# A change to a kernel

A Trainium2 kernel in Tile for eight cores. Each change is traced through the code before it is run; then its result is given, and at the end why.

## The reference

~~~python
import numpy as np
import jax
import jax.numpy as jnp
def _softmax(x, axis=-1):
    return jax.nn.softmax(x, axis=axis)
def _gelu(x):
    return jax.nn.gelu(x, approximate=True)
def _silu(x):
    return jax.nn.silu(x)
def _sigmoid(x):
    return jax.nn.sigmoid(x)
def _layernorm(x, axis=-1, eps=1e-5):
    m = jnp.mean(x, axis=axis, keepdims=True)
    v = jnp.var(x, axis=axis, keepdims=True)
    return (x - m) / jnp.sqrt(v + eps)
def _scatter_add(tgt, idx, src, axis=0):
    return tgt.at[idx].add(src)
def _segment_sum(src, seg, n):
    return jax.ops.segment_sum(src, seg, n)
kernel_name = 'mk_conv_preact_d1_conv_nchw256_61aab5'
def setup_float32(seed: int = 0):
    np.random.seed(seed)
    _w = jnp.asarray
    def _rec_inputs():
        import jax
        import jax.numpy as jnp
        _gk = jax.random.key(0)
        x = -0.0002928 + 1 * jax.random.normal(jax.random.fold_in(_gk, 1), (4, 256, 64, 64), jnp.float32)
        return x
    x = _rec_inputs()
    def _L0_conv_setup():
        import jax, jax.numpy as jnp
        import numpy as np
        B, C, H, W = (4, 256, 64, 64)
        CQ = C // 4
        key = jax.random.key(0)
        k1, k2, k3, k4, k5 = jax.random.split(key, 5)
        x = jax.random.normal(k1, (B, C, H, W), dtype=jnp.float32)
        Wq = jax.random.normal(k2, (CQ, C), dtype=jnp.float32) * (1.0 / np.sqrt(C))
        Wk = jax.random.normal(k3, (CQ, C), dtype=jnp.float32) * (1.0 / np.sqrt(C))
        Wv = jax.random.normal(k4, (C, C), dtype=jnp.float32) * (1.0 / np.sqrt(C))
        gamma = jax.random.normal(k5, (1,), dtype=jnp.float32)
        return {'x': x, 'Wq': Wq, 'Wk': Wk, 'Wv': Wv, 'gamma': gamma}
    _L0_conv_all = _L0_conv_setup()
    _L0_conv_in = {k: v for k, v in _L0_conv_all.items() if k in ('Wq', 'Wk', 'Wv', 'gamma', )}
    del _L0_conv_all
    return {
        "x": x,
        "L0_conv_Wq": _L0_conv_in["Wq"],
        "L0_conv_Wk": _L0_conv_in["Wk"],
        "L0_conv_Wv": _L0_conv_in["Wv"],
        "L0_conv_gamma": _L0_conv_in["gamma"],
    }
def reference_float32(x, L0_conv_Wq, L0_conv_Wk, L0_conv_Wv, L0_conv_gamma):
    import jax
    import jax.numpy as jnp
    def _L0_conv_ref(x, Wq, Wk, Wv, gamma):
        import jax, jax.numpy as jnp
        import numpy as np
        B, C, H, W = (4, 256, 64, 64)
        CQ = C // 4
        size = x.shape
        xf = x.reshape(size[0], size[1], -1)
        f = jnp.einsum('qc,bcn->bqn', Wq, xf)
        g = jnp.einsum('qc,bcn->bqn', Wk, xf)
        h = jnp.einsum('vc,bcn->bvn', Wv, xf)
        scores = jnp.einsum('bqn,bqm->bnm', f, g)
        beta = jax.nn.softmax(scores, axis=1)
        o = jnp.einsum('bvn,bnm->bvm', h, beta)
        out = gamma[0] * o + xf
        return out.reshape(size)
    def _gn(v, G=32, eps=1e-5):
        B_, C_, H_, W_ = v.shape
        g = v.reshape(B_, G, C_ // G, H_, W_)
        m = jnp.mean(g, axis=(2, 3, 4), keepdims=True)
        s = jnp.var(g, axis=(2, 3, 4), keepdims=True)
        return ((g - m) / jnp.sqrt(s + eps)).reshape(v.shape)
    def _ln_c(v, eps=1e-6):
        m = jnp.mean(v, axis=1, keepdims=True)
        s = jnp.var(v, axis=1, keepdims=True)
        return (v - m) / jnp.sqrt(s + eps)
    def _ln_t(v, eps=1e-5):
        m = jnp.mean(v, axis=-1, keepdims=True)
        s = jnp.var(v, axis=-1, keepdims=True)
        return (v - m) / jnp.sqrt(s + eps)
    def _to_tokens(v):
        B_, C_, H_, W_ = v.shape
        return v.reshape(B_, C_, H_ * W_).transpose(0, 2, 1)
    def _from_tokens(t, like):
        B_, C_, H_, W_ = like.shape
        return t.transpose(0, 2, 1).reshape(B_, C_, H_, W_)
    x = x + _L0_conv_ref(_gn(x), L0_conv_Wq, L0_conv_Wk, L0_conv_Wv, L0_conv_gamma)
    return x
_drawn_inputs = setup_float32
def setup_float32(seed=0):
    import zlib
    import numpy as np
    out = dict(_drawn_inputs(seed))
    spreads = {}
    factors = {}
    for name, (base, spread) in spreads.items():
        noise = np.random.default_rng([zlib.crc32(name.encode()), seed]).standard_normal(out[name].shape)
        drawn = base * np.exp(spread * noise) if base else spread * noise
        out[name] = jnp.asarray(drawn.astype(out[name].dtype))
    for name, factor in factors.items():
        out[name] = (out[name] * factor).astype(out[name].dtype)
    return out
def setup_inputs():
    return {k: jnp.asarray(v).astype(jnp.bfloat16) for k, v in setup_float32(0).items()}
def reference(**inputs):
    out = reference_float32(**{k: v.astype(jnp.float32) for k, v in inputs.items()})
    return jax.tree.map(lambda v: v.astype(jnp.bfloat16), out)
~~~

## The kernel

This version passes the check below.

~~~python
import concourse.bass as bass
from concourse import mybir
from concourse.libnrt import PhysicalAddress, get_dma_mask_from_physical, logical_to_physical_core_id
from concourse.kernels.custom_comms.mesh import tile_mesh_allgather_device
from concourse.masks import make_identity
BF16 = mybir.dt.bfloat16
F32 = mybir.dt.float32
ACTF = mybir.ActivationFunctionType
ALU = mybir.AluOpType
ET = mybir.EngineType
C, N, CQ, HALF, W = 256, 4096, 64, 2048, 256
NCH = N // 128
NBLK = HALF // W
NQ = NCH // 4
SHIFT = -60.0
BN = (0, 1, 2, 3, 7)
NBN = len(BN)
GRAM = (4, 5, 6)
GROUP = [list(range(8))]
DLIMIT = 2.0 ** 100
def input_shard_spec():
    return {"x": (("core_a", "core_b"), None, None, None)}
def kernel(tc, ins, outs):
    nc = tc.nc
    x = ins["x"]
    out = outs[0]
    xf = x.rearrange("o (k p) h w -> (o p) k (h w)", p=128)
    outv = out.rearrange("b (k p) h w -> b p k (h w)", p=128)
    with (
        tc.sbuf_pool(name="big", bufs=1) as big,
        tc.sbuf_pool(name="pp", bufs=3) as ppool,
        tc.sbuf_pool(name="work", bufs=2) as work,
        tc.sbuf_pool(name="rdp", bufs=3) as rdp,
        tc.psum_pool(name="ps", bufs=1) as ps,
    ):
        recv = [big.tile([128, 7, 2, W], BF16, name=f"recv{b}") for b in range(NBLK - 1)]
        outt = [big.tile([128, 2, W], BF16, name=f"outt{b}") for b in range(NBLK - 1)]
        recl = [[big.tile([128, n, W], BF16, name=f"recl{t}{n}") for n in (3, 4)] for t in range(2)]
        outl = [big.tile([128, W], BF16, name=f"outl{t}") for t in range(2)]
        xs = big.tile([128, 2, N], BF16, name="xs")
        xm = big.tile([128, 2, HALF], BF16, name="xm")
        tres = big.tile([128, 2, HALF], F32, name="tres")
        xT = big.tile([128, NCH, 2, 130], BF16, name="xT")
        f2 = big.tile([128, NCH // 2, 128], BF16, name="f2")
        wv32 = big.tile([128, 2, C], F32, name="wv32")
        g2 = big.tile([128, 512], BF16, name="g2")
        gt = big.tile([128, 3, W], BF16, name="gt")
        gx = big.tile([128, 3, W], BF16, name="gx")
        wqk = big.tile([128, C], BF16, name="wqk")
        wv = big.tile([128, 2, C], BF16, name="wv")
        w32 = big.tile([128, 2, 4, CQ], BF16, name="w32")
        wb = big.tile([128, 2, 4, CQ], BF16, name="wb")
        wvb = big.tile([128, 2, C], BF16, name="wvb")
        ident = big.tile([128, 128], BF16, name="ident")
        ones = big.tile([128, 512], BF16, name="ones")
        bd = big.tile([128, 16, 8], F32, name="bd")
        bdc = big.tile([128, 128], F32, name="bdc")
        gam = big.tile([128, 1], BF16, name="gam")
        junk = [big.tile([128, 128], F32, name=f"junk{k}") for k in range(2)]
        st = big.tile([128, 2, NBN, 6], F32, name="st")
        mv = big.tile([128, 2, 2], F32, name="mv")
        nb = big.tile([128, 2], F32, name="nb")
        chk = big.tile([128, NBLK], F32, name="chk")
        okj = big.tile([128, NBLK], F32, name="okj")
        okc = big.tile([128, 1], F32, name="okc")
        every = big.tile([128, 8, 1], F32, name="every")
        ones32 = big.tile([128, 1], F32, name="ones32")
        fsum = big.tile([1, 1], F32, name="fsum")
        bad = big.tile([1, 1], mybir.dt.int32, name="bad")
        e2 = big.tile([128, 2, 2], F32, name="e2")
        gsb = big.tile([128, 2, 2], F32, name="gsb")
        m2 = big.tile([128, 2], F32, name="m2")
        vg = big.tile([128, 2], F32, name="vg")
        a = big.tile([128, 2], F32, name="a")
        ga = big.tile([128, 2], F32, name="ga")
        a1 = big.tile([128, 2], F32, name="a1")
        bb = big.tile([128, 2], F32, name="bb")
        nm = big.tile([128, 2, 3], BF16, name="nm")
        nhalf = big.tile([128, 2], F32, name="nhalf")
        bias = big.tile([128, 2], F32, name="bias")
        cst = big.tile([128, 2], F32, name="cst")
        for q in range(8):
            nc.sync.dma_start(out=xs[:, :, q * 512:(q + 1) * 512], in_=xf[:, :, q * 512:(q + 1) * 512])
            if q == 1:
                nc.scalar.dma_start(out=wqk[0:CQ, :], in_=ins["L0_conv_Wq"][:, :])
                nc.scalar.dma_start(out=wqk[CQ:128, :], in_=ins["L0_conv_Wk"][:, :])
        pid = nc.sync.partition_id()
        moff = nc.sync.snap((pid % 2) * HALF)
        nc.sync.dma_start(out=xm[:, :, 0:512], in_=xf[:, :, bass.ds(moff, 512)])
        nc.sync.dma_start(out=wv[:], in_=ins["L0_conv_Wv"].rearrange("(t p) c -> p t c", p=128))
        nc.sync.dma_start(out=gam[:], in_=ins["L0_conv_gamma"].rearrange("(o g) -> o g", o=1).to_broadcast([128, 1]))
        nc.sync.dma_start(out=xm[:, :, 512:HALF], in_=xf[:, :, bass.ds(moff + 512, HALF - 512)])
        nc.vector.memset(ones[:], 1.0)
        make_identity(nc, ident[:])
        nc.vector.memset(xT[:, :, :, 128:129], 1.0)
        nc.gpsimd.memset(bd[:], 1.0 / (8 * N))
        nc.gpsimd.affine_select(out=bd[:], in_=bd[:], compare_op=ALU.is_ge, fill=0.0, base=0,
                                pattern=[[-8, 16], [0, 8]], channel_multiplier=1)
        nc.gpsimd.affine_select(out=bd[:], in_=bd[:], compare_op=ALU.is_ge, fill=0.0, base=7,
                                pattern=[[8, 16], [0, 8]], channel_multiplier=-1)
        nc.gpsimd.tensor_scalar(bdc[:], bd[:].rearrange("p g e -> p (g e)"), 512.0 * NBN, None, ALU.mult)
        nc.gpsimd.memset(nhalf[:], -0.5)
        nc.gpsimd.memset(ones32[:], 1.0)
        with tc.manual_schedule(engines={ET.PE, ET.Activation, ET.DVE}):
            wu_n = [0]
            def warm(n, bank=7):
                wu_n[0] += 1
                wu = ps.tile([128, 512], F32, name=f"wu{wu_n[0]}", offset=bank * 2048)
                for i in range(n):
                    nc.tensor.matmul(wu[:], ones[:, 0:128], ones[:], start=True, stop=True)
            warm(5)
            G = [ps.tile([128, 129], F32, name=f"G{k}", offset=(4 + k) * 2048) for k in range(2)]
            def gram(q):
                for i in range(4):
                    for k in range(2):
                        ch = 4 * q + i
                        nc.tensor.matmul(G[k][:], xT[:, ch, k, 0:128], xT[:, ch, k, 0:129],
                                         start=(ch == 4 * GRAM[0]), stop=(ch == 4 * GRAM[-1] + 3))
            def transposes(q, bank, i0=0, i1=4):
                tx = ps.tile([128, i1 - i0, 2, 128], BF16, name=f"tx{q}_{i0}", offset=bank * 2048)
                for i in range(i0, i1):
                    for k in range(2):
                        ch = 4 * q + i
                        nc.tensor.transpose(tx[:, i - i0, k, :], xs[:, k, ch * 128:(ch + 1) * 128], ident[:])
                return tx
            def xt_evac(q, tx, i0, i1, eng):
                (nc.scalar.copy if eng == "a" else nc.vector.tensor_copy)(xT[:, 4 * q + i0:4 * q + i1, :, 0:128], tx[:])
            def stats(i):
                for k in range(2):
                    nc.vector.bn_stats(st[:, k, i, :], xs[:, k, BN[i] * 512:(BN[i] + 1) * 512])
            for i in range(NBN - 1):
                stats(i)
            tx0 = transposes(0, 0)
            xt_evac(0, tx0, 0, 4, "a")
            tx1 = transposes(1, 1)
            xt_evac(1, tx1, 0, 4, "a")
            tx2 = transposes(2, 2)
            tw = ps.tile([128, 2, 128], BF16, name="tw", offset=6 * 2048)
            for k in range(2):
                nc.tensor.transpose(tw[:, k, :], wqk[:, k * 128:(k + 1) * 128], ident[:])
            for k in range(2):
                nc.scalar.copy(w32[:, k, :, :].rearrange("p (h d) c -> p h d c", d=2),
                               tw[:, k, :].rearrange("p (h o c) -> p h o c", h=2, o=1).to_broadcast([128, 2, 2, CQ]))
            tx3 = transposes(3, 3)
            tx4 = transposes(4, 7)
            xt_evac(4, tx4, 0, 4, "a")
            tx5 = transposes(5, 0)
            xt_evac(5, tx5, 0, 4, "a")
            tx6 = [transposes(6, 1, 0, 2), transposes(6, 6, 2, 4)]
            xt_evac(6, tx6[0], 0, 2, "a")
            xt_evac(6, tx6[1], 2, 4, "v")
            gram(4)
            stats(NBN - 1)
            gram(5)
            gram(6)
            xt_evac(2, tx2, 0, 4, "a")
            warm(2, 0)
            gs = ps.tile([128, 2, 2], F32, name="gs", offset=6 * 2048)
            for k in range(2):
                nc.vector.bn_aggr(mv[:, k, :], st[:, k, :, :])
            for k in range(2):
                nc.vector.scalar_tensor_tensor(mv[:, k, 1:2], mv[:, k, 0:1], mv[:, k, 0:1], mv[:, k, 1:2], ALU.mult, ALU.add)
            for k in range(2):
                nc.scalar.copy(e2[:, 1 - k, 0:1], G[1 - k][:, 128:129])
                nc.vector.scalar_tensor_tensor(junk[k][:], G[k][:, 0:128], 1.0, ident[:], ALU.mult, ALU.mult, accum_out=e2[:, k, 1:2])
            nc.tensor.matmul(gs[:], bdc[:], mv[:], start=True, stop=False)
            nc.tensor.matmul(gs[:], bd[:].rearrange("p g e -> p (g e)"), e2[:], start=False, stop=True)
            tx7 = transposes(7, 2)
            tv = ps.tile([128, 2, 2, 128], BF16, name="tv", offset=0)
            for k in range(2):
                for t in range(2):
                    nc.tensor.transpose(tv[:, k, t, :], wv[:, t, k * 128:(k + 1) * 128], ident[:])
            warm(3, 1)
            nc.scalar.activation(m2[:], gs[:, :, 0], ACTF.Square)
            nc.vector.scalar_tensor_tensor(vg[:], gs[:, :, 1], 1e-5, m2[:], ALU.add, ALU.subtract)
            xt_evac(3, tx3, 0, 4, "a")
            xt_evac(7, tx7, 0, 4, "a")
            nc.scalar.copy(wv32[:], tv[:].rearrange("p k t c -> p k (t c)"))
            nc.vector.tensor_copy(gsb[:], gs[:])
            nc.vector.tensor_scalar(nb[:], mv[:, :, 0], -512.0 * NBN / N, None, ALU.mult)
            nc.gpsimd.tensor_tensor(a[:], vg[:], nhalf[:], ALU.pow)
            mg = gsb[:, :, 0]
            nc.vector.tensor_scalar(nm[:, :, 0], mg, -1.0, None, ALU.mult)
            nc.vector.scalar_tensor_tensor(nm[:, :, 2], e2[:, :, 0], -1.0 / N, nb[:], ALU.mult, ALU.add)
            nc.vector.scalar_tensor_tensor(nm[:, :, 1], mg, -1.0, nm[:, :, 0], ALU.mult, ALU.subtract)
            for h in range(2):
                for k in range(2):
                    nc.vector.tensor_scalar(wb[:, k, 2 * h:2 * h + 2, :], w32[:, k, 2 * h:2 * h + 2, :], a[:, k:k + 1], None, ALU.mult)
            pj_n = [0]
            def pjtile():
                bank = (4, 5, 6, 7, 5, 4, 6, 6, 7)[pj_n[0]]
                pj_n[0] += 1
                return ps.tile([128, 512], F32, name=f"pj{pj_n[0]}", offset=bank * 2048)
            def mm_f(grp, pj=None, r0=0, r1=4):
                pj = pjtile() if pj is None else pj
                xg = [xs[:, k, grp * 1024:(grp + 1) * 1024].rearrange("p (r j c) -> p r j c", j=2, c=128) for k in range(2)]
                for k in range(2):
                    for j in range(2):
                        nc.tensor.matmul(pj[64 * j:64 * j + 64, r0 * 128:r1 * 128], wb[:, k, j, :], xg[k][:, r0:r1, j, :],
                                         start=(k == 0), stop=(k == 1), skip_group_check=True)
                return pj
            def mm_g(c0, c1, pj):
                for k in range(2):
                    for j in range(2):
                        nc.tensor.matmul(pj[64 * j:64 * j + 64, c0:c1], wb[:, k, 2 + j, :], xm[:, k, c0:c1],
                                         start=(k == 0), stop=(k == 1), skip_group_check=True)
            def proj_g(i0, i1):
                pj = pjtile()
                for i in range(i0, i1):
                    for k in range(2):
                        for j in range(2):
                            c0 = (2 * i + 2 + j) * W
                            nc.tensor.matmul(pj[64 * j:64 * j + 64, (i - i0) * W:(i - i0 + 1) * W], wb[:, k, 2 + j, :], xm[:, k, c0:c0 + W],
                                             start=(k == 0), stop=(k == 1), skip_group_check=True)
                evac(gt[:, i0:i1, :].rearrange("p i m -> p (i m)"), pj[:, 0:(i1 - i0) * W], bias[:, 1:2], "v")
                for j in range(2):
                    nc.sync.dma_start(out=gx[64 * j:64 * j + 64, i0:i1, :], in_=gt[64 - 64 * j:128 - 64 * j, i0:i1, :])
            def g_cols(j, b, c0=0, c1=W):
                if b < 2:
                    return g2[64 * j:64 * j + 64, b * W + c0:b * W + c1]
                src = gt if b % 2 == j else gx
                return src[64 * j:64 * j + 64, b // 2 - 1, c0:c1]
            def mm_bias(w, cols):
                for j in range(2):
                    terms = [(k, c) for c in cols for k in range(2)]
                    for n, (k, c) in enumerate(terms):
                        nc.tensor.matmul(bp[64 * j:64 * j + 64, w:w + 1], wb[:, k, 2 * w + j, :], nm[:, k, c:c + 1],
                                         start=(n == 0), stop=(n == len(terms) - 1), skip_group_check=True)
            def evac(dst, src, b, eng):
                if eng == "a":
                    nc.scalar.activation(dst, src, ACTF.Identity, bias=b)
                else:
                    nc.vector.tensor_scalar(dst, src, b, None, ALU.add)
            def f_cols(grp, lo=0, hi=4):
                return f2[:, 4 * grp + lo:4 * grp + hi, :].rearrange("p r c -> p (r c)")
            def proj_f(grp, eng):
                evac(f_cols(grp), mm_f(grp)[:], bias[:, 0:1], eng)
            bp = ps.tile([128, 2], F32, name="bp", offset=3 * 2048)
            pf = mm_f(0, r1=2)
            mm_bias(0, (2,))
            mm_bias(1, (0, 1))
            pg = pjtile()
            mm_g(0, W, pg)
            nc.vector.tensor_copy(bias[:], bp[:])
            evac(f_cols(0, 0, 2), pf[:, 0:256], bias[:, 0:1], "a")
            evac(g2[:, 0:W], pg[:, 0:W], bias[:, 1:2], "v")
            pf1 = mm_f(0, pjtile(), r0=2)
            evac(f_cols(0, 2, 4), pf1[:, 256:512], bias[:, 0:1], "a")
            pf2 = mm_f(1)
            def vconst1():
                nc.vector.tensor_scalar(ga[:], a[:], gam[:, 0:1], None, ALU.mult)
                nc.vector.tensor_scalar(a1[:], a[:], 1.0, None, ALU.add)
                nc.vector.scalar_tensor_tensor(bb[:], mg, -1.0, a[:], ALU.mult, ALU.mult)
                for k in range(2):
                    nc.vector.tensor_scalar(wvb[:, k, :], wv32[:, k, :], ga[:, k:k + 1], None, ALU.mult)
            def vconst2():
                cp = ps.tile([128, 2, 2], F32, name="cp", offset=7 * 2048)
                for t in range(2):
                    for k in range(2):
                        nc.tensor.matmul(cp[:, t, :], wvb[:, k, t * 128:(t + 1) * 128], nm[:, k, 0:2], start=(k == 0), stop=(k == 1))
                nc.vector.tensor_add(cst[:], cp[:, :, 0], bb[:])
                nc.vector.tensor_add(cst[:], cp[:, :, 1], cst[:])
                for k in range(2):
                    nc.gpsimd.tensor_scalar(tres[:, k, :], xm[:, k, :], a1[:, k:k + 1], cst[:, k:k + 1], ALU.mult, ALU.add)
            steps = [(b, q) for b in range(NBLK) for q in range(NQ)]
            ptile = {}
            accs = {}
            tree = {}
            def scores(s):
                b, q = steps[s]
                S = ps.tile([128, 2, 2, W], F32, name=f"S{s}", offset=(s % 2) * 4096)
                for i in range(2):
                    for j in range(2):
                        ch = 4 * q + 2 * i + j
                        nc.tensor.matmul(S[:, j, i, :], f2[64 * j:64 * j + 64, ch // 2, :],
                                         g_cols(j, b), start=True, stop=True)
                if s % 2 == 0:
                    ptile[s // 2] = ppool.tile([128, 2, 2, 2, W], BF16, name="P")
                nc.scalar.activation(ptile[s // 2][:, s % 2, :, :, :], S[:], ACTF.Exp, bias=SHIFT)
            def sums(s):
                b, q = steps[s]
                if q % 2 == 0:
                    return
                P = ptile[s // 2]
                u = work.tile([128, 2, 2, W], BF16, name="u1", bufs=3)
                nc.vector.tensor_add(u[:], P[:, 0, :, :, :], P[:, 1, :, :, :])
                if b == NBLK - 1:
                    tree[("l", q // 2)] = u
                    if q == 5:
                        l2 = work.tile([128, 2, 2, W], BF16, name="u2")
                        nc.vector.tensor_add(l2[:], tree[("l", 0)][:], tree[("l", 1)][:])
                        l3 = work.tile([128, 2, 2, W], BF16, name="u3")
                        nc.vector.tensor_add(l3[:], l2[:], u[:])
                        tree["last"] = [l3]
                    if q == 7:
                        tree["last"].append(u)
                        for fn in late:
                            fn()
                    return
                if q % 4 == 1:
                    tree[1] = u
                else:
                    u2 = work.tile([128, 2, 2, W], BF16, name="u2")
                    nc.vector.tensor_add(u2[:], tree[1][:], u[:])
                    if q == 3:
                        tree[2] = u2
                    else:
                        tree[("u4", b)] = fold(tree[2], u2)
            def fold(p, r):
                u3 = work.tile([128, 2, 2, W], BF16, name="u3")
                nc.vector.tensor_add(u3[:], p[:], r[:])
                u4 = work.tile([128, 2, W], BF16, name="u4")
                nc.vector.tensor_add(u4[:], u3[:, 0, :, :], u3[:, 1, :, :])
                u5 = work.tile([128, W], BF16, name="u5")
                nc.vector.tensor_add(u5[:], u4[:, 0, :], u4[:, 1, :])
                return u5
            def pv(s, ks=(0, 1)):
                b, q = steps[s]
                if q == 0:
                    accs[b] = [ps.tile([128, 2, W], F32, name=f"acc{b}_{j}", offset=(4 + 2 * (b % 2) + j) * 2048)
                               for j in range(2)]
                P = ptile[s // 2]
                for jj in range(2):
                    for i in range(2):
                        ch = 4 * q + 2 * i + jj
                        for k in ks:
                            for j in range(2):
                                nc.tensor.matmul(accs[b][j][:, k, :], xT[64 * j:64 * j + 64, ch, k, 0:128],
                                                 P[64 * j:64 * j + 64, s % 2, jj, i, :],
                                                 start=(ch == 0 and k == 0), stop=(ch == NCH - 1), skip_group_check=True)
            def check(b, d, rd):
                j = work.tile([128, W], F32, name="cj")
                nc.vector.scalar_tensor_tensor(j[:, 0:d.shape[1]], d, 1.0, rd, ALU.mult, ALU.add, accum_out=chk[:, b:b + 1])
            def epilogue1(b):
                ysb = work.tile([128, 2, W], F32, name="ysb")
                nc.scalar.copy(ysb[:], accs[b][1][:])
                y = rdp.tile([128, 2, W], BF16, name="y")
                nc.vector.tensor_add(y[:], accs[b][0][:], ysb[:])
                return y
            late = []
            def denominator(b):
                base = 4 + 2 * (b % 2)
                u5 = tree[("u4", b)]
                rj = [ps.tile([128, W], F32, name=f"rep{b}_{j}", offset=(base + j) * 2048) for j in range(2)]
                for j in range(2):
                    nc.tensor.matmul(rj[j][:], ones[64 * j:64 * j + 64, 0:128], u5[64 * j:64 * j + 64, :], start=True, stop=True)
                r1 = work.tile([128, W], F32, name="r1")
                nc.scalar.copy(r1[:], rj[1][:])
                d = work.tile([128, W], F32, name="d")
                nc.vector.tensor_add(d[:], rj[0][:], r1[:])
                rd = rdp.tile([128, 1, W], F32, name="rd")
                nc.vector.reciprocal(rd[:, 0, :], d[:])
                if b == NBLK - 2:
                    late.append(lambda: check(b, d[:], rd[:, 0, :]))
                else:
                    check(b, d[:], rd[:, 0, :])
                rds[b] = rd
            def output(bs):
                base = 4 + 2 * (bs[-1] % 2)
                for i, b in enumerate(bs):
                    o = ps.tile([128, 2, W], F32, name=f"o{b}", offset=(base + i) * 2048)
                    for t in range(2):
                        for k in range(2):
                            nc.tensor.matmul(o[:, t, :], wvb[:, k, t * 128:(t + 1) * 128], pend[b][:, k, :],
                                             start=(k == 0), stop=(k == 1))
                    om = work.tile([128, 2, W], F32, name="om")
                    nc.vector.tensor_tensor(om[:], o[:], rds[b][:].to_broadcast([128, 2, W]), ALU.mult)
                    nc.vector.tensor_add(outt[b][:], om[:], tres[:, :, b * W:(b + 1) * W])
            def last_denominator(b):
                parts = [u[:, jj, i, :] for u in tree["last"] for jj in range(2) for i in range(2)]
                dT = ps.tile([128, 2], F32, name="dT", offset=4 * 2048)
                for mt in range(2):
                    for n, p in enumerate(parts):
                        nc.tensor.matmul(dT[:, mt:mt + 1], p[:, mt * 128:(mt + 1) * 128], ones[:, 0:1],
                                         start=(n == 0), stop=(n == len(parts) - 1))
                rd = work.tile([128, 2], F32, name="rdT")
                nc.vector.reciprocal(rd[:], dT[:])
                diag = work.tile([128, 2, 128], BF16, name="diag")
                for mt in range(2):
                    nc.vector.tensor_scalar(diag[:, mt, :], ident[:], rd[:, mt:mt + 1], None, ALU.mult)
                def safe():
                    check(b, dT[:], rd[:])
                    nc.vector.tensor_scalar(okj[:], chk[:], DLIMIT, None, ALU.is_lt, ALU.add, accum_out=okc[:])
                return diag, safe
            def last_evac(b, k):
                nc.vector.tensor_copy(ylast[0][:, k, :], accs[b][0][:, k, :])
                nc.scalar.copy(ylast[1][:, k, :], accs[b][1][:, k, :])
            def last_epilogue(b, diag, safe):
                o = [ps.tile([128, W], F32, name=f"ol{t}", offset=t * 2048) for t in range(2)]
                rr = ps.tile([128, 2, 128], F32, name="rr", offset=5 * 2048)
                def mm_o(t, k):
                    for j in range(2):
                        nc.tensor.matmul(o[t][:], wvb[:, k, t * 128:(t + 1) * 128], ylast[j][:, k, :],
                                         start=(k == 0 and j == 0), stop=(k == 1 and j == 1))
                mm_o(0, 0)
                nc.tensor.matmul(rr[:], ones[:, 0:128], diag[:], start=True, stop=True)
                mm_o(1, 0)
                mm_o(0, 1)
                mm_o(1, 1)
                safe()
                rd = work.tile([128, W], F32, name="rdl")
                nc.scalar.copy(rd[:], rr[:].rearrange("p t m -> p (t m)"))
                for t in range(2):
                    om = work.tile([128, W], F32, name="oml")
                    nc.vector.tensor_tensor(om[:], o[t][:], rd[:], ALU.mult)
                    nc.vector.tensor_add(outl[t][:], om[:], tres[:, t, b * W:(b + 1) * W])
            ylast = [work.tile([128, 2, W], BF16, name=f"yl{j}") for j in range(2)]
            pend = {}
            rds = {}
            ns = len(steps)
            scores(0)
            scores(1)
            evac(f_cols(1), pf2[:], bias[:, 0:1], "v")
            pg = pjtile()
            mm_g(W, 512, pg)
            evac(g2[:, W:512], pg[:, W:512], bias[:, 1:2], "v")
            proj_f(2, "v")
            proj_f(3, "v")
            issued = 2
            for s in range(ns):
                b, q = steps[s]
                while issued < min(s + 3, ns):
                    scores(issued)
                    issued += 1
                sums(s)
                if s == ns - 1:
                    pv(s, (0,))
                    last_evac(b, 0)
                    rd_last = last_denominator(b)
                    pv(s, (1,))
                    last_evac(b, 1)
                else:
                    pv(s)
                if b == 0 and q == 3:
                    vconst1()
                if b == 0 and q == 4:
                    vconst2()
                    proj_g(0, 2)
                    proj_g(2, 3)
                if b > 0 and q == 1:
                    denominator(b - 1)
                if b == NBLK - 1 and q == 2:
                    output([b - 1])
                if b > 0 and b % 2 == 0 and q == 3:
                    output([b - 2, b - 1])
                if q == NQ - 1 and b < NBLK - 1:
                    pend[b] = epilogue1(b)
            last_epilogue(NBLK - 1, *rd_last)
        pieces = [(range(1, 8), recv[b][:], outt[b][:], lambda r, b=b: recv[b][:, r - 1, :, :], (0, 1), b) for b in range(NBLK - 1)]
        pieces += [(rs, recl[t][n][:], outl[t][:], lambda r, t=t, n=n, rs=rs: recl[t][n][:, r - rs[0], :], (t,), NBLK - 1)
                   for n, rs in enumerate((range(1, 4), range(4, 8))) for t in range(2)]
        with tc.collective(replica_groups=GROUP, sems=len(pieces) + 1,
                           shared_outs=[p[1] for p in pieces] + [every[:]]) as cc:
            def gather(part, first):
                for arm in tc.SwitchCoreId([ET.Pool, ET.SP], n=256):
                    par = arm.node_id_4 & 1
                    rank = arm.logical % 8
                    base = arm.logical - rank
                    tgt = logical_to_physical_core_id(base, par, trn_type="TRN2")
                    pa = PhysicalAddress.from_phys(tgt)
                    if not rank and first:
                        cc.wait_entry_barrier(synchronizes=[p[1] for p in pieces])
                    def own_store(src, kk, b):
                        cols = slice(b * W, (b + 1) * W)
                        own = outv[0, :, :, cols] if len(kk) == 2 else outv[0, :, kk[0], cols]
                        nc.sync.dma_start(out=own, in_=src)
                    if not rank and not first:
                        for t in range(2):
                            own_store(outl[t][:], (t,), NBLK - 1)
                    for i in part:
                        rs, rall, src, slot, kk, b = pieces[i]
                        if rank:
                            if rank in rs:
                                mask = get_dma_mask_from_physical(int(arm) % 128, tgt)
                                cc.remote_dma(slot(rank), src, remote_sem=cc.sems[i],
                                              pid=pa.pnc, routing_id=arm.pa.rid, dma_engine_mask=mask)
                            continue
                        tot = 0
                        for r in rs:
                            sp = logical_to_physical_core_id(base + r, par, trn_type="TRN2")
                            tot += bin(get_dma_mask_from_physical(sp, tgt)).count("1")
                        if first:
                            own_store(src, kk, b)
                        cc.wait_inc(cc.sems[i], tot, acquire=[rall])
                        for k in kk:
                            got = rall[:, :, k, :] if len(kk) == 2 else rall
                            for h in (1, 0):
                                r0 = rs[0] + (rs[0] + h) % 2
                                m0 = h * HALF + b * W
                                (nc.gpsimd if rs[-1] == 3 and kk == (1,) else nc.sync).dma_start(out=outv[r0 // 2:rs[-1] // 2 + 1, :, k, m0:m0 + W].rearrange("b p m -> p b m"),
                                                  in_=got[:, r0 - rs[0]::2, :])
            gather(range(0, NBLK - 1), True)
            inc = cc.remote_dma_broadcast_einops(every[:], okc[:], remote_sem=cc.sems[len(pieces)], repeat="R p f -> S p R f")
            gather(range(NBLK - 1, NBLK + 3), False)
            cc.wait_inc(cc.sems[len(pieces)], inc, acquire=[every[:]])
        fl = ps.tile([1, 8], F32, name="fl", offset=3 * 2048)
        nc.tensor.matmul(fl[:], ones32[:], every[:].rearrange("p r f -> p (r f)"), start=True, stop=True)
        nc.vector.tensor_reduce(fsum[:], fl[:], mybir.AxisListType.X, ALU.add)
        nc.vector.tensor_scalar(bad[:], fsum[:], 8.0 * 128 * NBLK - 0.5, None, ALU.is_lt)
        any_bad = nc.values_load(bad[0:1, 0:1], min_val=0, max_val=1)
        with tc.If(any_bad > 0):
            with tc.sbuf_pool(name="slow", bufs=1) as slow:
                for b in range(NBLK):
                    cols = slice(b * W, (b + 1) * W)
                    neg = slow.tile([128, 2, 2, 128], BF16, name="neg")
                    for mt in range(2):
                        mx = slow.tile([128, 8], F32, name="mx")
                        for grp in range(4):
                            for j in range(2):
                                ST = ps.tile([128, 512], F32, name=f"ST{grp}{j}{mt}{b}", offset=(grp % 2 * 2 + j) * 2048)
                                nc.tensor.matmul(ST[:], g_cols(j, b, mt * 128, (mt + 1) * 128),
                                                 f2[64 * j:64 * j + 64, 4 * grp:4 * grp + 4, :].rearrange("p r c -> p (r c)"),
                                                 start=True, stop=True)
                                nc.vector.tensor_reduce(mx[:, 2 * grp + j:2 * grp + j + 1], ST[:], mybir.AxisListType.X, ALU.max)
                        top = slow.tile([128, 1], F32, name="top")
                        nc.vector.tensor_reduce(top[:], mx[:], mybir.AxisListType.X, ALU.max)
                        thi = slow.tile([128, 1], BF16, name="thi")
                        nc.vector.tensor_scalar(thi[:], top[:], -1.0, None, ALU.mult)
                        nhi = slow.tile([128, 1], F32, name="nhi")
                        nc.vector.tensor_copy(nhi[:], thi[:])
                        nlo = slow.tile([128, 1], F32, name="nlo")
                        nc.vector.scalar_tensor_tensor(nlo[:], top[:], -1.0, nhi[:], ALU.mult, ALU.subtract)
                        nc.vector.tensor_scalar(neg[:, 0, mt, :], ident[:], nhi[:], None, ALU.mult)
                        nc.vector.tensor_scalar(neg[:, 1, mt, :], ident[:], nlo[:], None, ALU.mult)
                    ya = [ps.tile([128, W], F32, name=f"ya{k}{b}", offset=(4 + k) * 2048) for k in range(2)]
                    da = ps.tile([128, W], F32, name=f"da{b}", offset=6 * 2048)
                    for ch in range(NCH):
                        j = ch % 2
                        first, last = ch == 0, ch == NCH - 1
                        S = ps.tile([128, W], F32, name=f"Sx{ch}{b}", offset=(ch % 4) * 2048)
                        nc.tensor.matmul(S[:], f2[64 * j:64 * j + 64, ch // 2, :], g_cols(j, b), start=True, stop=False)
                        for h in range(2):
                            nc.tensor.matmul(S[:], ones[:, 0:128], neg[:, h, :, :], start=False, stop=(h == 1))
                        P = slow.tile([128, W], BF16, name=f"Px{ch % 2}")
                        nc.scalar.activation(P[:], S[:], ACTF.Exp)
                        for k in range(2):
                            nc.tensor.matmul(ya[k][:], xT[:, ch, k, 0:128], P[:], start=first, stop=last)
                        nc.tensor.matmul(da[:], ones[:, 0:128], P[:], start=first, stop=last)
                    y = slow.tile([128, 2, W], BF16, name="yx")
                    for k in range(2):
                        nc.vector.tensor_copy(y[:, k, :], ya[k][:])
                    rd = slow.tile([128, 1, W], F32, name="rdx")
                    nc.vector.reciprocal(rd[:, 0, :], da[:])
                    o = ps.tile([128, 2, W], F32, name=f"ox{b}", offset=7 * 2048)
                    for t in range(2):
                        for k in range(2):
                            nc.tensor.matmul(o[:, t, :], wvb[:, k, t * 128:(t + 1) * 128], y[:, k, :], start=(k == 0), stop=(k == 1))
                    om = slow.tile([128, 2, W], F32, name="omx")
                    nc.vector.tensor_tensor(om[:], o[:], rd[:].to_broadcast([128, 2, W]), ALU.mult)
                    ob = slow.tile([128, 2 * W], BF16, name="ob")
                    nc.vector.tensor_add(ob[:].rearrange("p (k m) -> p k m", k=2), om[:], tres[:, :, cols])
                    got = xs[:, 0, :].rearrange("p (r f) -> p r f", r=8)
                    tile_mesh_allgather_device(tc, got, ob[:], "R p f -> S p R f", replica_groups=GROUP)
                    for r in range(8):
                        m0 = (r % 2) * HALF + b * W
                        nc.sync.dma_start(out=outv[r // 2, :, :, m0:m0 + W],
                                          in_=got[:, r, :].rearrange("p (k m) -> p k m", k=2))
~~~

## The check

Each version is built for the chip and then run in the instruction-level simulator with its race detector on. The run must end, and the outputs must be finite and agree with the reference within bounds. A version can fail by a data race, a semaphore race, a deadlock, NaN or inf, wrong values, a read of memory that it has not written, or a refusal by the build. The simulator fills memory that was never written with NaN and refuses most reads of bytes that still belong to an earlier tile. Tile gives a tile its slot at its first write; tiles of one tag take their slots in the order in which the code first writes them, while other ready work may be reordered; a deadlock over slots is found when the kernel is built.

## Change 1, to the kernel above

~~~diff
--- before.py
+++ after.py
@@ -54,7 +54,9 @@
         ident = big.tile([128, 128], BF16, name="ident")
         ones = big.tile([128, 512], BF16, name="ones")
         bd = big.tile([128, 16, 8], F32, name="bd")
-        bdc = big.tile([128, 128], F32, name="bdc")
+        bdc = [big.tile([128, 128], F32, name=f"bdc{k}") for k in range(2)]
+        e7 = big.tile([128, 2], F32, name="e7")
+        sq7 = big.tile([128, 512], BF16, name="sq7")
         gam = big.tile([128, 1], BF16, name="gam")
         junk = [big.tile([128, 128], F32, name=f"junk{k}") for k in range(2)]
         st = big.tile([128, 2, NBN, 6], F32, name="st")
@@ -98,7 +100,8 @@
                                 pattern=[[-8, 16], [0, 8]], channel_multiplier=1)
         nc.gpsimd.affine_select(out=bd[:], in_=bd[:], compare_op=ALU.is_ge, fill=0.0, base=7,
                                 pattern=[[8, 16], [0, 8]], channel_multiplier=-1)
-        nc.gpsimd.tensor_scalar(bdc[:], bd[:].rearrange("p g e -> p (g e)"), 512.0 * NBN, None, ALU.mult)
+        for k in range(2):
+            nc.gpsimd.tensor_scalar(bdc[k][:], bd[:].rearrange("p g e -> p (g e)"), 512.0 * (NBN - k), None, ALU.mult)
         nc.gpsimd.memset(nhalf[:], -0.5)
         nc.gpsimd.memset(ones32[:], 1.0)
         with tc.manual_schedule(engines={ET.PE, ET.Activation, ET.DVE}):
@@ -124,7 +127,7 @@
                         nc.tensor.transpose(tx[:, i - i0, k, :], xs[:, k, ch * 128:(ch + 1) * 128], ident[:])
                 return tx
             def xt_evac(q, tx, i0, i1, eng):
-                (nc.scalar.copy if eng == "a" else nc.vector.tensor_copy)(xT[:, 4 * q + i0:4 * q + i1, :, 0:128], tx[:])
+                (nc.scalar.copy if eng == "a" else nc.vector.tensor_copy)(xT[:, 4 * q + i0:4 * q + i1, :, 0:128], tx[0][:, tx[1]:tx[2], :, :] if isinstance(tx, tuple) else tx[:])
             def stats(i):
                 for k in range(2):
                     nc.vector.bn_stats(st[:, k, i, :], xs[:, k, BN[i] * 512:(BN[i] + 1) * 512])
@@ -144,40 +147,48 @@
             tx3 = transposes(3, 3)
             tx4 = transposes(4, 7)
             xt_evac(4, tx4, 0, 4, "a")
-            tx5 = transposes(5, 0)
-            xt_evac(5, tx5, 0, 4, "a")
-            tx6 = [transposes(6, 1, 0, 2), transposes(6, 6, 2, 4)]
+            tx5 = [transposes(5, 0, 0, 2), transposes(5, 1, 2, 4)]
+            tx6 = [transposes(6, 6, 0, 2), transposes(6, 7, 2, 4)]
+            xt_evac(5, tx5[0], 0, 2, "a")
+            xt_evac(5, tx5[1], 2, 4, "v")
             xt_evac(6, tx6[0], 0, 2, "a")
             xt_evac(6, tx6[1], 2, 4, "v")
             gram(4)
-            stats(NBN - 1)
             gram(5)
             gram(6)
-            xt_evac(2, tx2, 0, 4, "a")
-            warm(2, 0)
+            tx7 = transposes(7, 1)
             gs = ps.tile([128, 2, 2], F32, name="gs", offset=6 * 2048)
-            for k in range(2):
-                nc.vector.bn_aggr(mv[:, k, :], st[:, k, :, :])
+            nc.scalar.activation(sq7[:], xs[:, 1, 7 * 512:], ACTF.Square, accum_out=e7[:, 1:2])
+            nc.scalar.activation(sq7[:], xs[:, 1, 7 * 512:], ACTF.Copy, accum_out=e7[:, 0:1])
+            nc.vector.bn_stats(st[:, 0, NBN - 1, :], xs[:, 0, 7 * 512:])
+            for k in range(2):
+                nc.vector.bn_aggr(mv[:, k, :], st[:, k, 0:NBN - k, :])
             for k in range(2):
                 nc.vector.scalar_tensor_tensor(mv[:, k, 1:2], mv[:, k, 0:1], mv[:, k, 0:1], mv[:, k, 1:2], ALU.mult, ALU.add)
             for k in range(2):
                 nc.scalar.copy(e2[:, 1 - k, 0:1], G[1 - k][:, 128:129])
                 nc.vector.scalar_tensor_tensor(junk[k][:], G[k][:, 0:128], 1.0, ident[:], ALU.mult, ALU.mult, accum_out=e2[:, k, 1:2])
-            nc.tensor.matmul(gs[:], bdc[:], mv[:], start=True, stop=False)
-            nc.tensor.matmul(gs[:], bd[:].rearrange("p g e -> p (g e)"), e2[:], start=False, stop=True)
-            tx7 = transposes(7, 2)
+            for k in range(2):
+                nc.tensor.matmul(gs[:, k, :], bdc[k][:], mv[:, k, :], start=True, stop=False, skip_group_check=True)
+            bdf = bd[:].rearrange("p g e -> p (g e)")
+            nc.tensor.matmul(gs[:, 1, :], bdf, e7[:], start=False, stop=False, skip_group_check=True)
+            nc.tensor.matmul(gs[:], bdf, e2[:], start=False, stop=True, skip_group_check=True)
+            xt_evac(2, (tx2, 0, 2), 0, 2, "a")
             tv = ps.tile([128, 2, 2, 128], BF16, name="tv", offset=0)
             for k in range(2):
                 for t in range(2):
                     nc.tensor.transpose(tv[:, k, t, :], wv[:, t, k * 128:(k + 1) * 128], ident[:])
-            warm(3, 1)
+            warm(3, 7)
             nc.scalar.activation(m2[:], gs[:, :, 0], ACTF.Square)
             nc.vector.scalar_tensor_tensor(vg[:], gs[:, :, 1], 1e-5, m2[:], ALU.add, ALU.subtract)
+            nc.vector.tensor_copy(wv32[:], tv[:].rearrange("p k t c -> p k (t c)"))
+            xt_evac(2, (tx2, 2, 4), 2, 4, "a")
             xt_evac(3, tx3, 0, 4, "a")
             xt_evac(7, tx7, 0, 4, "a")
-            nc.scalar.copy(wv32[:], tv[:].rearrange("p k t c -> p k (t c)"))
             nc.vector.tensor_copy(gsb[:], gs[:])
-            nc.vector.tensor_scalar(nb[:], mv[:, :, 0], -512.0 * NBN / N, None, ALU.mult)
+            nc.vector.tensor_scalar(nb[:, 0:1], mv[:, 0, 0:1], -512.0 * NBN / N, None, ALU.mult)
+            nc.vector.tensor_scalar(nb[:, 1:2], mv[:, 1, 0:1], -512.0 * (NBN - 1) / N, None, ALU.mult)
+            nc.vector.scalar_tensor_tensor(nb[:, 1:2], e7[:, 0:1], -1.0 / N, nb[:, 1:2], ALU.mult, ALU.add)
             nc.gpsimd.tensor_tensor(a[:], vg[:], nhalf[:], ALU.pow)
             mg = gsb[:, :, 0]
             nc.vector.tensor_scalar(nm[:, :, 0], mg, -1.0, None, ALU.mult)
~~~

### Trace

1. Hunks in order.
 - `bdc` becomes a list of two F32 tiles; new `e7` [128,2] F32 and `sq7` [128,512] BF16 join pool `big`.
 - GpSimd fills `bdc[k]` with `bd` times 512·(5−k).
 - `xt_evac` accepts a tuple `(tile, lo, hi)`.
 - tx5 is split over banks 0 and 1, tx6 over banks 6 and 7. `stats(NBN - 1)` and `warm(2, 0)` go; tx7 moves to bank 1, ahead of the `gs` matmuls.
 - Chunk 7 of k=1 is summed on ScalarE into `e7`; k=0 keeps `bn_stats`; `bn_aggr` takes `0:NBN - k`.
 - The `gs` accumulation (bank 6) becomes four matmuls, on parts of the tile and then all of it.
 - tx2 is evacuated in two halves, `wv32` is copied by VectorE, `warm` moves to bank 7, and `nb` is built per k.

2. Space. `big` before, in bytes: recv 50176, outt 7168, recl 7168, outl 1024, xs 16384, xm 8192, tres 16384, xT 16640, f2 4096, wv32 2048, g2 1024, gt and gx 3072, wqk 512, four weight tiles 4096, ident 256, ones 1024, bd 512, bdc 512, junk 1024, and small ones about 494: 141806. Adding pp 12288, work about 40976, rdp 6144 and slow about 7190 gives 208404. The change adds 512 + 8 + 1024 = 1544, giving 209948 against about 208 KiB. Padding of some thirty small tiles adds under 1 KiB. It fits as far as the printed tiles show; scratch inside `tile_mesh_allgather_device` is not printed.

3. Banks of the split transposes. tx5_0 in bank 0 follows tx0, evacuated by ScalarE. tx5_2 in bank 1 follows tx1, likewise. tx6_0 in bank 6 follows `tw`, read by the two `w32` copies, and tx6_2 in bank 7 follows tx4. ScalarE runs tx0, tx1, w32, tx4, tx5_0, tx6_0; VectorE runs stats 0–3, tx5_2, tx6_2. Could TensorE wait on an evacuation that itself waits for a later TensorE instruction? Each awaited evacuation reads a transpose issued earlier, so there is no cycle. tx7 in bank 1 waits for tx5_2's VectorE evacuation, placed before everything that needs tx7. Each half tile is 2·2·128·2 = 1024 bytes, inside one bank.

4. Coverage of `xT`. `gram(4)` reads chunks 16–19, `gram(5)` 20–23, `gram(6)` 24–27. `xt_evac(5, tx5[0], 0, 2, "a")` writes 20–21 and the "v" call 22–23; the tx6 pair writes 24–27. All are written before the gram. tx2's halves write chunks 8–9 and 10–11, shapes [128,2,2,128] on both sides. `pv` reads them much later. `isinstance(tx, tuple)` is false for list elements of tx5 and tx6, which arrive as tiles.

5. New ScalarE instructions. `xs[:, 1, 7 * 512:]` is columns 3584:4096, 512 elements, matching `sq7`. The accumulator adds the fp32 results, so bf16 rounding of `sq7` does not enter `e7`. Square goes to `e7[:, 1:2]`, Copy to `e7[:, 0:1]`: the (sum, square sum) order of `mv` and `e2`. `sq7` is written twice on one engine and nothing reads it. No fault here.

6. VectorE statistics. For k=0, `st[:, 0, 0:5]` is written by stats 0–3 and the new `bn_stats`. For k=1 only `0:4` is read, and 0–3 are written; the unwritten `st[:, 1, 4]` is never read. Weights: 512·5 = 2560 columns for k=0, and 512·4 = 2048 for k=1 plus 512 in `e7`; with the gram's 1536, both reach 4096. `nb` for k=1 is −2048·mean/4096 − e7/4096, which is right. The arithmetic is sound as intended.

7. The `gs` group, one 16-byte-wide tile in bank 6, all 128 partitions, so all four quadrants. The lines are:
 `nc.tensor.matmul(gs[:, k, :], bdc[k][:], mv[:, k, :], start=True, stop=False, skip_group_check=True)` for k = 0 and 1, then `gs[:, 1, :]` with `e7`, `start=False`, then `gs[:]` with `e2`, `start=False`.
 Does the second `start=True` leave the first one's columns alone? The Trainium skill's PSUM page says that a matmul with the first flag clears the written bits of the whole 2 KiB bank on every quadrant it writes, whichever bytes it covers, and that a later matmul without the flag overwrites where a bit is clear.

8. Run by hand, columns (k, stat):
 - k=0 matmul: all bank bits cleared; columns 0–1 written with the 2560-column part, bits 0–1 set.
 - k=1 matmul: all bank bits cleared again, bits 0–1 included; columns 2–3 written, bits 2–3 set. Data in 0–1 stays, bits now clear.
 - `e7` matmul on columns 2–3: bits set, adds.
 - `e2` matmul on columns 0–3: columns 2–3 add; columns 0–1 have clear bits and are overwritten.
 So `gs[:, 0, :]` ends as the contribution of `e2` alone, the three gram chunks, 3/8 of the columns. TensorE matmuls run in program order, so this happens on every schedule.

9. Could `start` mean something narrower in this kernel? `pv` uses `start=(ch == 0 and k == 0)`, so its k=1 columns begin with `start=False` and rely on the bank-wide clear by k=0. That agrees with step 7. `vconst2` and `proj_g` put a second start in one bank on the same quadrants only after the earlier column group has finished accumulating, so they are not hurt. `skip_group_check=True` on all the `gs` matmuls switches off a group check, so no refusal over groups is shown by the lines.

10. Size of the error. With x of about unit variance, `gs[:, 0, 1]` is about 0.375 in place of 1, the mean near 0, so `vg` is about 0.375 and `a[:, 0]` about 1.63 instead of 1. Then `a1` for channels 0–127 is about 2.63 instead of 2, so `tres` is off by about 0.63·x on half the output. `wb` scales queries and keys too, changing the softmax. `vg` stays positive, so `ALU.pow` gives no NaN; scores grow by under a factor of two, and an exceeded `DLIMIT` would lead to the slow path, which uses the same wrong `f2`, `g2` and `tres`. The result is finite and wrong.

11. Remaining places. `tv` in bank 0 follows tx5_0, evacuated before. `warm(3, 7)` follows tx6_2, evacuated by VectorE. `wv32` copied by VectorE reads `tv` and precedes `vconst1`. `S0` needs banks 0–1 after `tv` and tx7, `S1` banks 2–3 after both tx2 halves, tx3 and `bias`'s copy of `bp`; all those reads are issued earlier. New VectorE operands start at partition 0 and no instruction takes two PSUM inputs. No race or cycle appears.

12. Weighing. Layout, order and coverage close. One fault is certain: the second `start=True` in bank 6 makes the `e2` matmul overwrite the k=0 statistics. The forecast is finite values far from the reference in channels 0–127 and, through attention, elsewhere.

Verdict before the run: it gives wrong values (chance of passing: 3 in 100).

### Result

The version gave wrong values.

~~~text
AssertionError: relative error 5.048393e-01 > 2e-2
assert 0.5048392906187051 < 0.02
~~~

## Trying a fix

Steps 7 and 8 found this fault. The relative error 5.048393e-01 (0.5048392906187051 in the assert line) against 2e-2 is the finite, wrong output of step 10. The repair must let only the k=0 matmul clear bank 6, as `pv` does in its banks.

~~~diff
--- before.py
+++ after.py
@@ -170,5 +170,5 @@
                 nc.vector.scalar_tensor_tensor(junk[k][:], G[k][:, 0:128], 1.0, ident[:], ALU.mult, ALU.mult, accum_out=e2[:, k, 1:2])
             for k in range(2):
-                nc.tensor.matmul(gs[:, k, :], bdc[k][:], mv[:, k, :], start=True, stop=False, skip_group_check=True)
+                nc.tensor.matmul(gs[:, k, :], bdc[k][:], mv[:, k, :], start=(k == 0), stop=False, skip_group_check=True)
             bdf = bd[:].rearrange("p g e -> p (g e)")
             nc.tensor.matmul(gs[:, 1, :], bdf, e7[:], start=False, stop=False, skip_group_check=True)
~~~

The k=0 matmul clears the bits of bank 6 in all quadrants. The k=1 matmul then finds clear bits in its own columns and overwrites them, leaving the k=0 bits set, so `e7` and `e2` add. The weights reach 4096 columns for both k. No tile, bank or instruction is added. The remaining risk is a small statistics slip hidden under the large error; the rest of the arithmetic recounts cleanly. Chance of passing: 94 in 100.

The patched version passed the check.

The run confirms the cure: with `start=(k == 0)` the check passes, though the patched version was not run on a chip. Bank 6 still gets its clear from the k=0 matmul. The patch gives up no part of the change; the printed lines show no other place to mend. A pass within 2e-2 does not prove each statistic exact.

"The repair must let only the k=0 matmul clear bank 6" is too strong: finishing the k=0 sum before k=1 starts would also serve.

## Why change 1 failed

The Trainium skill's PSUM page decides this: the first flag clears the written bits, not the data, of the whole bank on each quadrant written, and a later matmul without it overwrites where a bit is clear. The page measured this on trn2 silicon, so a chip would be harmed too, with wrong sums and no error. Before the change, one `start=True` matmul spanned all of `gs[:]`, and `e2` followed it.

The trace in hindsight. The forecast before the run was right. Steps 7 and 8 decided it, and the patched version's pass bears them out.

Step 2 is slightly off: "slow about 7190" recounts to 7214, so the total is 209972, still under about 208 KiB. Step 10's "scores grow by under a factor of two" holds only in root mean square (about 1.83); terms confined to channels 0–127 grow by 1.63 squared, about 2.67. Whether the slow path ran in the failing version is not shown.

The first result settles that the build accepted the kernel. The pass after a change to one flag shows that no second fault kept the check from passing.

To carry over. When one accumulation over a whole PSUM tile is split into column groups, follow the written bits of the bank matmul by matmul: a second `start=True` in the same bank and quadrants, issued before the first group finishes, makes that group's next matmul overwrite its sum.
